# A change to a kernel

A Trainium2 kernel in raw Bass. Each change is traced through the code before it is run; then its result is given, and at the end why.

## The inputs

From the reference program:

~~~python
kernel_name = 'mk_conv_seq_d4_conv_nhwc256_r2_e030a0'
~~~

The reference program's inputs, by name, type and shape:

~~~text
x: float32 [4, 64, 128, 128]
L0_conv_w1: float32 [16, 64]
L0_conv_bn1_gamma: float32 [16]
L0_conv_bn1_beta: float32 [16]
L0_conv_bn1_mean: float32 [16]
L0_conv_bn1_var: float32 [16]
L0_conv_x_min: float32 [16, 4]
L0_conv_x_max: float32 [16, 4]
L0_conv_y_min: float32 [16, 4]
L0_conv_y_max: float32 [16, 4]
L0_conv_bn2_gamma: float32 [64]
L0_conv_bn2_beta: float32 [64]
L0_conv_bn2_mean: float32 [64]
L0_conv_bn2_var: float32 [64]
L1_conv_ln1_w: float32 [4, 64]
L1_conv_ln1_b: float32 [4, 64]
L1_conv_ln2_w: float32 [4, 64]
L1_conv_ln2_b: float32 [4, 64]
L1_conv_w1: float32 [4, 2, 64, 64]
L1_conv_w2: float32 [4, 2, 64, 64]
L1_conv_b1: float32 [4, 2, 64]
L1_conv_b2: float32 [4, 2, 64]
L1_conv_mlp_w1: float32 [4, 64, 256]
L1_conv_mlp_b1: float32 [4, 256]
L1_conv_mlp_w2: float32 [4, 256, 64]
L1_conv_mlp_b2: float32 [4, 64]
L2_conv_w1: float32 [16, 64]
L2_conv_bn1_gamma: float32 [16]
L2_conv_bn1_beta: float32 [16]
L2_conv_bn1_mean: float32 [16]
L2_conv_bn1_var: float32 [16]
L2_conv_x_min: float32 [16, 4]
L2_conv_x_max: float32 [16, 4]
L2_conv_y_min: float32 [16, 4]
L2_conv_y_max: float32 [16, 4]
L2_conv_bn2_gamma: float32 [64]
L2_conv_bn2_beta: float32 [64]
L2_conv_bn2_mean: float32 [64]
L2_conv_bn2_var: float32 [64]
L3_conv_w1: float32 [16, 64]
L3_conv_bn1_gamma: float32 [16]
L3_conv_bn1_beta: float32 [16]
L3_conv_bn1_mean: float32 [16]
L3_conv_bn1_var: float32 [16]
L3_conv_x_min: float32 [16, 4]
L3_conv_x_max: float32 [16, 4]
L3_conv_y_min: float32 [16, 4]
L3_conv_y_max: float32 [16, 4]
L3_conv_bn2_gamma: float32 [64]
L3_conv_bn2_beta: float32 [64]
L3_conv_bn2_mean: float32 [64]
L3_conv_bn2_var: float32 [64]
~~~

## The kernel

This version passes the check below. Parts that the changes do not touch are left out, as marked.

~~~python
from contextlib import ExitStack
import numpy as np
import concourse.bass as bass
from concourse import mybir
F32 = mybir.dt.float32
F16 = mybir.dt.float16
I32 = mybir.dt.int32
ALU = mybir.AluOpType
ACT = mybir.ActivationFunctionType
AX = mybir.AxisListType
P = 128
B, C = 4, 64
NB = 4
K = C // NB
HALF = P // 2
L = 4
HID = 256
HC = HID // P
KW = P // 2 + 1
THR = 0.01
BANK = 512
# ... lines 22 to 24 left out
U_CHUNKS = U_ROWS * P // BANK
# ... lines 26 to 32 left out
def constants():
# ... lines 34 to 39 left out
    turn = 2 * np.pi * (np.outer(n, n) % P) / P
    out[DFT_H] = np.cos(turn)
    out[DFT_H][HALF + 1:] = -np.sin(turn[HALF + 1:])
    out[DFT_HI] = np.cos(turn)
    out[DFT_HI][:, HALF + 1:] = np.sin(turn[:, HALF + 1:])
    out[DFT_W][:, :KW] = np.cos(turn[:, :KW]) / P
    out[DFT_W][:, KW:] = -np.sin(turn[:, 1:KW - 1]) / P
    real = 2 * np.cos(turn[:KW]) / P
    real[0], real[HALF] = 1 / P, np.cos(turn[HALF]) / P
    imag = -2 * np.sin(turn[1:HALF]) / P
# ... lines 50 to 69 left out
def box_layer(nc, layer, const, w, turns, src, dst, zd, s_par, s_z_out):
    tag = f"box{layer}"
    par_before, z_before = layer * 16 * N_PAR, layer * 16 * UNITS // 4
    with ExitStack() as ctx:
        def sb(name, shape):
            return ctx.enter_context(nc.sbuf_tensor(f"{tag}_{name}", shape, F32))
        def psum(name):
            return ctx.enter_context(nc.psum_tensor(f"{tag}_{name}", [P, BANK], F32))
# ... lines 78 to 81 left out
        delta, ident = sb("delta", [P, 2, P]), sb("ident", [P, P])
# ... lines 83 to 93 left out
        zs = sb("zs", [P, 4, BANK])
# ... lines 95 to 133 left out
        with nc.Block() as block:
            @block.sync
            def _(sp):
                def load_unit(t):
# ... lines 138 to 140 left out
                    sp.dma_start(xc[0:C, t % RING, :].rearrange("c (p q) -> c p q", q=P),
                                 src["half"](b, 0)[:, j * U_ROWS:(j + 1) * U_ROWS, :]).then_inc(s_unit[t % RING], 16)
# ... lines 143 to 178 left out
            def _(pool):
# ... lines 180 to 183 left out
                par += [(delta[:, 0, :], const[DELTA_Z]), (delta[:, 1, :], const[DELTA]), (ident[:], const[IDENT])]
# ... lines 185 to 192 left out
                def make_raw(i, u):
                    if not is_first_group(i):
                        pool.wait_ge(s_taps, i * 3 + u - 2)
                    for axis in range(2):
                        e = edges[:, axis, :, bass.ds((i * 3 + u) * NB, NB)]
                        d = delta[:, axis, None, None, :].broadcast_to([P, 2, NB, P])
                        ins = nc.gpsimd.tensor_tensor(raw[:, u, 2 * axis:2 * axis + 2], d,
                                                      e[:, :, :, None].broadcast_to([P, 2, NB, P]), ALU.add)
# ... lines 201 to 216 left out
            def _(dve):
# ... lines 218 to 234 left out
                V.tensor_scalar(inv1[:], bn1r[:, 1, :], BN1_EPS, None, ALU.add).then_inc(s_var1, 1)
# ... lines 236 to 242 left out
                V.tensor_scalar(inv1c[:], bn1c[:, 0:1], BN1_EPS, None, ALU.add).then_inc(s_var, 1)
# ... lines 244 to 248 left out
                def second_bn():
                    dve.wait_ge(s_par, par_before + 16 * N_PAR)
                    V.tensor_scalar(t2[:, 0, :], bn2[:, 3, :], BN2_EPS, None, ALU.add).then_inc(s_var, 1)
# ... lines 252 to 264 left out
                for t in range(0, UNITS, 2):
# ... lines 266 to 268 left out
                    V.tensor_scalar(zs[:, t % 4, :], banks[z_banks[t % 4]][:], bias1[:, 1:2], None, ALU.add
# ... lines 270 to 280 left out
                def group(i):
                    for l in range(steps(i)):
# ... lines 283 to 288 left out
                        V.tensor_tensor(summed[:, l % 2], pre[:, l % 2], res, ALU.add).then_inc(s_sum, 1)
# ... lines 290 to 294 left out
            def _(act):
# ... lines 296 to 299 left out
                def load_upper(t):
# ... lines 301 to 303 left out
                    act.dma_start(xc[C:P, t % RING, :].rearrange("c (p q) -> c p q", q=P),
                                  src["half"](b, 1)[:, j * U_ROWS:(j + 1) * U_ROWS, :]).then_inc(s_unit[t % RING], 16)
# ... lines 306 to 349 left out
            def _(pe):
                pe.wait_ge(s_w1, 2)
                for t in range(UNITS):
# ... lines 353 to 355 left out
                    for j in range(U_CHUNKS):
                        mm = nc.tensor.matmul(banks[z_banks[t % 4]][j * 2 * K:(j + 1) * 2 * K, :], w1bd[:],
                                              xc[:, t % RING, j * BANK:(j + 1) * BANK], start=True, stop=True)
                    mm.then_inc(s_z_mm, 1)
# ... lines 360 to 372 left out
                def second(i, l):
# ... lines 374 to 379 left out
                    if turns:
                        for j in range(NB):
                            nc.tensor.transpose(banks[5 + l % 3][:, j * P:(j + 1) * P], x[:, u, b, j, :], ident[:])
                    pe.wait_ge(s_h1, i * GROUP_STEPS + l + 1)
                    for j in range(NB):
                        h, t = half1[:, l % 2, j, :], taps[:, u, 1, j, :]
                        mm = nc.tensor.matmul(banks[2 + l % 3][:, j * P:(j + 1) * P], t if turns else h,
                                              h if turns else t, start=True, stop=True)
                    mm.then_inc(s_f2, 1)
# ... lines 389 to 400 left out
def box_rows(nc, layer, const, w, src, dst, zd, s_par, s_z_out):
# ... lines 402 to 404 left out
    with ExitStack() as ctx:
        def sb(name, shape):
            return ctx.enter_context(nc.sbuf_tensor(f"{tag}_{name}", shape, F32))
        def psum(name):
            return ctx.enter_context(nc.psum_tensor(f"{tag}_{name}", [P, BANK], F32))
# ... lines 410 to 413 left out
        delta, ident = sb("delta", [P, 2, P]), sb("ident", [P, P])
# ... lines 415 to 428 left out
        work = sb("work", [P, 12, BANK])
        rows = work[:, 0:8].rearrange("p (t j) q -> p t j q", t=2)
# ... lines 431 to 437 left out
        s_turn, s_rows_dve, s_rows_act = sem("turn"), sem("rows_dve"), sem("rows_act")
# ... lines 439 to 445 left out
        with nc.Block() as block:
# ... lines 447 to 473 left out
            def _(pool):
# ... lines 475 to 478 left out
                par += [(delta[:, 0, :], const[DELTA_Z1]), (delta[:, 1, :], const[DELTA]), (ident[:], const[IDENT])]
# ... lines 480 to 487 left out
                def make_raw(k):
                    if k >= 2:
                        pool.wait_ge(s_taps, k - 1)
                    for axis in range(2):
                        e = edges[:, axis, :, k * NB:(k + 1) * NB]
                        d = delta[:, axis, None, None, :].broadcast_to([P, 2, NB, P])
                        ins = nc.gpsimd.tensor_tensor(raw[:, k % 2, 2 * axis:2 * axis + 2], d,
                                                      e[:, :, :, None].broadcast_to([P, 2, NB, P]), ALU.add)
# ... lines 496 to 506 left out
            def _(dve):
# ... lines 508 to 522 left out
                V.tensor_scalar(inv1[:], bn1r[:, 1, :], BN1_EPS, None, ALU.add).then_inc(s_var1, 1)
# ... lines 524 to 530 left out
                V.tensor_scalar(inv1c[:], bn1c[:, 0:1], BN1_EPS, None, ALU.add).then_inc(s_var, 1)
# ... lines 532 to 536 left out
                def second_bn():
                    dve.wait_ge(s_par, par_before + 16 * N_PAR)
                    V.tensor_scalar(t2[:, 0, :], bn2[:, 3, :], BN2_EPS, None, ALU.add).then_inc(s_var, 1)
# ... lines 540 to 550 left out
                def z_out(t):
# ... lines 552 to 554 left out
                    V.tensor_scalar(zs[:, t % 4], banks[z_banks[t % 2]][:], bias1[:, 1:2], None, ALU.add
# ... lines 556 to 558 left out
                for t in range(UNITS + 1):
                    if t < UNITS:
                        for j in (1, 3):
# ... lines 562 to 564 left out
                            V.tensor_copy(rows[:, t % 2, j], banks[turn_banks[j]][:]).then_inc(s_rows_dve, 1)
# ... lines 566 to 574 left out
                for s in range(STEPS):
# ... lines 576 to 578 left out
                    V.tensor_tensor(summed[:, s % 2], pre[:, s % 2], res, ALU.add).then_inc(s_sum, 1)
# ... lines 580 to 583 left out
            def _(act):
# ... lines 585 to 601 left out
                for t in range(UNITS + 1):
                    if t < UNITS:
                        for j in (0, 2):
# ... lines 605 to 607 left out
                            nc.scalar.activation(rows[:, t % 2, j], banks[turn_banks[j]][:], ACT.Copy
# ... lines 609 to 635 left out
            def _(pe):
                pe.wait_ge(s_par, par_before + 16 * N_PAR)
                pe.wait_ge(s_w1, 2)
                for t in range(UNITS + 1):
                    if t < UNITS:
                        b, g = divmod(t, UNITS // B)
                        pe.wait_ge(s_image[t], 16)
                        for j in range(4):
                            if t >= 1:
                                pe.wait_ge((s_rows_act, s_rows_dve)[j % 2], 2 * t - 1 + j // 2)
                            for r in range(4):
                                h = 32 * g + 8 * j + 2 * r
                                mm = nc.tensor.transpose(banks[turn_banks[j]][:, r * P:(r + 1) * P],
                                                         x[:, b, h:h + 2].rearrange("p h c -> p (h c)"), ident[:])
                            mm.then_inc(s_turn, 1)
                    u = t - 1
                    if u >= 0:
# ... lines 653 to 656 left out
                        for j in range(4):
                            mm = nc.tensor.matmul(banks[z_banks[u % 2]][j * 2 * K:(j + 1) * 2 * K, :], w1bd[:],
                                                  rows[:, u % 2, j], start=True, stop=True)
                        mm.then_inc(s_z_mm, 1)
# ... lines 661 to 669 left out
                def second(s):
# ... lines 671 to 677 left out
                    for j in range(NB):
                        mm = nc.tensor.matmul(banks[2 + s % 3][:, j * P:(j + 1) * P], taps[:, k % 3, 1, j, :],
                                              half1[:, s % 2, j, :], start=True, stop=True)
                    mm.then_inc(s_f2, 1)
# ... lines 682 to 686 left out
        clear(nc, [s_par1, s_par_c, s_var1, s_sqrt1, s_w1, s_bias1, s_step, s_sqrt, s_var, s_turn, s_rows_dve, s_rows_act,
                   s_z_mm, s_z_dve, s_z_act] + s_image + s_z_ld
                  + [s_raw, s_clip, s_taps, s_bn2, s_f1, s_h1, s_f2, s_pre, s_sum, s_relu] + s_out)
        nc.all_engine_barrier()
GROUPS_K = (K + 2) // 3
GROUP_STEPS = 3 * B
N_PAR = 4 + 4 + 3
N_CHUNK = 17
GROUPS = C // 4
HB = 8
BLOCKS = P // HB
SH = 2 * HB
LOADS = 4
INVERSES = HALF // HB
SETS = 4
RUNS = B * L
SQ = 1
N_WLOAD = 22
RSQRT_GUESS = 0x5F3759DF
CUBIC = 3.0 / 8.0
ROOT_STEPS = 12
def image_of(n):
    return n // 8 * 2 + n % 2
def layer_of(n):
    return n // 2 % L
def fresh(n):
    return n < 0 or layer_of(n) == L - 1
# ... lines 714 to 722 stand in the diff
    if slot <= SPECTRUM_SLOT:
        return U_FORWARD + 4 * (slot - FORWARD_SLOT)
    if slot <= BACKWARD_SLOT:
        return min(U_SPECTRUM + slot - SPECTRUM_SLOT, U_BACKWARD)
    if slot <= NEXT_SLOTS[0]:
        return U_BACKWARD + 4 * (slot - BACKWARD_SLOT)
    return U_NEXT + sum(slot > s for s in NEXT_SLOTS)
def parts_in(q, s):
    return range(parts_before(4 * q + s), parts_before(4 * q + s + 1))
def chunk(i):
    return 1 if i == 0 else 4
def first_kw(i):
    return HALF if i == 0 else 4 * (i - 1)
def strip_row(k, u):
    return 112 - SH * k if u else SH * k
def block_row(q):
    return strip_row(q // 4, q // 2 % 2) + q % 2 * HB
def strip_pieces(k, u):
    if not u:
        return [(0, SH * k, SH)]
    return [(0, 113 - SH * k, SH)] if k else [(0, 113, SH - 1), (SH - 1, HALF, 1)]
def has_second(number):
    return 0 <= number < SETS * RUNS
def has_first(number):
    return 0 <= number < SETS * RUNS
FIRST_ROOT, END_ROOT = -7, SETS * RUNS - 1
def strips_of(r):
# ... lines 750 to 754 left out
def strips_at(n, q):
    r = SETS * n + (q + 2) // 4
    lag = (1 - q) % 4
    return [(r, kind, u) for kind, u, at in strips_of(r) if at == lag] if FIRST_ROOT <= r < END_ROOT else []
def squares_before(r, kind=None, u=None):
    n = sum(len(strips_of(m)) for m in range(FIRST_ROOT, r))
    return n if kind is None else n + [(k, v) for k, v, _ in strips_of(r)].index((kind, u))
def root_step(nc, dve, step, n, view, j):
    V = nc.vector
# ... lines 764 to 768 left out
    elif j == 1:
        ins = V.scalar_tensor_tensor(out=v, in0=total_sq, scalar=1.0 / C, in1=v, op0=ALU.mult, op1=ALU.add)
    elif j == 2:
        ins = V.tensor_scalar(v, v, 0.0, LN_EPS, ALU.max, ALU.add)
    elif j == 3:
        ins = V.tensor_scalar(r.bitcast(I32), v.bitcast(I32), 1, None, ALU.logical_shift_right)
    elif j == 4:
        ins = V.tensor_scalar(r.bitcast(I32), r.bitcast(I32), -1.0, float(RSQRT_GUESS), ALU.mult, ALU.add)
# ... lines 777 to 780 left out
    elif j == 7:
        ins = V.scalar_tensor_tensor(out=total, in0=total, scalar=-10.0 / 3.0, in1=total, op0=ALU.add, op1=ALU.mult)
    elif j == 8:
        ins = V.scalar_tensor_tensor(out=r, in0=total, scalar=5.0, in1=r, op0=ALU.add, op1=ALU.mult)
    elif j == 10:
        ins = V.scalar_tensor_tensor(out=total, in0=total, scalar=-0.5 * CUBIC ** 3, in1=v, op0=ALU.mult, op1=ALU.mult)
    else:
        ins = V.scalar_tensor_tensor(out=r, in0=total, scalar=1.5 * CUBIC, in1=r, op0=ALU.add, op1=ALU.mult)
    n[0] += 1
    return ins.then_inc(step, 1)
def afno_layers(nc, const, w, src, dst):
    with ExitStack() as ctx:
# ... lines 793 to 798 left out
        def psum(name, cols=BANK):
            return ctx.enter_context(nc.psum_tensor(f"a_{name}", [P, cols], F32))
        sems = []
        wide = psum("wide", 2 * BANK)
        turned, result = psum("turned"), psum("result")
# ... lines 804 to 808 left out
        hidden = sb("hidden", [P, 2, HC, 2 * BANK])
        delta = sb("delta", [P, BANK])
        y2, yc = sb("y2", [P, 2, BANK]), sb("yc", [P, 2, BANK])
        sq = sb("sq", [P, SQ, SH, C])
        odd = sb("odd", [P, HB, C])
        upper = sb("upper", [P, C, SH])
        stage = sb("stage", [P, 2, SH, C])
        xf = sb("xf", [P, BANK])
        o1 = sb("o1", [P, BANK])
# ... lines 818 to 821 left out
        ident, dft_w, dft_h, dft_hi, idft_e, idft_o, sym_e, sym_o = (
            sb(n, [P, P]) for n in ("ident", "dft_w", "dft_h", "dft_hi", "idft_e", "idft_o", "sym_e", "sym_o"))
# ... lines 824 to 826 left out
        up_fold, up_b, up_b2 = sb("up_fold", [P, L, HID]), sb("up_b", [P, L, HC]), sb("up_b2", [P, L, HC])
        down, down_b = sb("down", [P, L, HC, C]), sb("down_b", [P, L])
        ln1, ln2 = sb("ln1", [P, L, 2]), sb("ln2", [P, L, 2])
        room = hidden[:].rearrange("p r j q -> p (r j q)")
# ... lines 831 to 840 left out
        s_sq, s_sq_read, s_root, s_y, s_fold = (sem(n) for n in ("sq", "sq_read", "root", "y", "fold"))
# ... lines 842 to 846 left out
        s_y2, s_tr, s_yc, s_up, s_hid, s_down, s_delta, s_back, s_res = (
            sem(n) for n in ("y2", "tr", "yc", "up", "hid", "down", "delta", "back", "res"))
        def four(a):
            return a.rearrange("p (a b) -> p a b", a=4)
        def rows(a):
            return a.rearrange("p (h c) -> p h c", c=C)
# ... lines 853 to 857 left out
        def strip_of(n, k, u):
            row = strip_row(k, u)
            return stage[:, u] if fresh(n) else x[:, row:row + SH]
# ... lines 861 to 867 left out
        def periods():
            for n in range(-2, RUNS + 1):
                for q in range(BLOCKS if n < RUNS else 2):
                    yield n, q
        def parts(n, q, s, inverse, forward, spectrum, backward):
            for u in parts_in(q, s):
                if u < U_FORWARD:
                    if 0 <= n < RUNS:
                        inverse(n, INVERSES // 2 + u)
                elif 0 <= n + 1 < RUNS:
                    if u < U_SPECTRUM:
                        forward(n + 1, u - U_FORWARD)
                    elif u < U_BACKWARD:
                        spectrum(n + 1, u - U_SPECTRUM)
                    elif u < U_NEXT:
                        backward(n + 1, u - U_BACKWARD)
                    else:
                        inverse(n + 1, u - U_NEXT)
        with nc.Block() as block:
            @block.sync
            def _(sp):
# ... lines 889 to 894 left out
                def spill(n, k, u):
                    row = strip_row(k, u)
                    sp.wait_ge(s_res, BLOCKS * n + 4 * k + 2 * u + 2)
                    for a, h, m in strip_pieces(k, u):
                        sp.dma_start(dst[image_of(n)][:, h:h + m], x[:, row + a:row + a + m]
# ... lines 900 to 904 left out
                def reload(n, k, u):
                    row = strip_row(k, u)
# ... lines 907 to 912 left out
                    for a, h, m in strip_pieces(k, u):
                        sp.dma_start(x[:, row + a:row + a + m], dst[image_of(n)][:, h:h + m]
                                     ).then_inc(s_reload[2 * k + u], 16)
                load_raw(-2)
                for t, i in ((ident, IDENT), (dft_w, DFT_W), (dft_h, DFT_H), (dft_hi, DFT_HI), (idft_e, IDFT_E),
# ... lines 918 to 920 left out
                for n, q in periods():
                    if q == 0 and n >= 0 and n + 2 < RUNS and fresh(n):
                        load_raw(n)
                    if q % 4 == 3 and 0 <= n < RUNS:
                        spill(n, q // 4, 0)
                    if q % 4 == 3 and n + 2 < RUNS and fresh(n):
                        store_stage(n, q // 4, 0)
                    if q % 4 == 3:
                        m, k = (n, q // 4 - 1) if q >= 4 else (n - 1, SETS - 1)
                        if 0 <= m + 1 < RUNS:
                            for u in range(2):
                                reload(m + 1, k, u)
                    if q % 4 == 0:
                        m, k = (n, q // 4 - 1) if q else (n - 1, SETS - 1)
                        if -2 <= m and m + 2 < RUNS and fresh(m):
                            store_stage(m, k, 1)
                    if q % 4 == 1:
                        m, k = (n, q // 4 - 1) if q > 1 else (n - 1, SETS - 1)
                        if 0 <= m < RUNS:
                            spill(m, k, 1)
                for k in range(SETS):
                    for u in range(2):
                        sp.wait_ge(s_spill[2 * k + u], spilled(k, u, RUNS - 1))
            @block.gpsimd
            def _(pool):
                G = nc.gpsimd
                def inverse(n, j):
                    pool.wait_ge(s_odd, INVERSES * n + j + 1)
                    pool.wait_ge(s_even, INVERSES * n + j + 1)
                    lo, m = 120 - HB * j, HB if j else HB - 1
                    if j == 0:
                        G.tensor_tensor(x[:, P - 1:P], x[:, P - 1:P], odd[:, HB - 1:HB], ALU.add)
# ... lines 953 to 955 left out
                def normalise(i):
                    if i % 4 == 0:
                        pool.wait_ge(s_root, i // 4 - 1 - FIRST_ROOT + 1)
                    if i >= 2:
                        pool.wait_ge(s_tr, i - 1)
                    row, r = block_row(i % BLOCKS), (i // 4 - 1) % SETS
                    r = stat[:, 3, r, 0, i % 4 * HB:(i % 4 + 1) * HB]
                    G.tensor_tensor(rows(y2[:, i % 2]), x[:, row:row + HB], r[:, :, None].broadcast_to([P, HB, C]),
                                    ALU.mult).then_inc(s_y2, 1)
                def next_y(n, k, u):
                    number = SETS * (n + 2) + k
                    pool.wait_ge(s_root, number - 7 - FIRST_ROOT + 1)
# ... lines 968 to 975 left out
                def fold(n, k, half):
# ... lines 977 to 979 left out
                    if half == 0:
                        pool.wait_ge(s_y, 2 * number + 2)
                        if k == 0:
                            G.tensor_copy(yn[:, :, HALF:HALF + 1], upper[:, :, SH - 1:SH])
                        G.tensor_tensor(yn[:, :, here], yn[:, :, mirrored], upper[:, :, 0:m], ALU.subtract)
                    else:
                        G.tensor_tensor(yn[:, :, mirrored], yn[:, :, mirrored], upper[:, :, 0:m], ALU.add
                                        ).then_inc(s_fold, 1)
                def spectrum(n, t):
                    for j in ((t - 3,) if t < N_CHUNK + 1 else (t - 3, t - 2)):
                        if 0 <= j < N_CHUNK:
                            masked(n, j)
                def masked(n, j):
                    before, mask = N_CHUNK * n, mag[:, j % 2, :, 0]
                    kw, lo = first_kw(j), 1 if j < 2 else 0
                    pool.wait_ge(s_top, 2 * (before + j + 1))
                    if j < 2:
                        ins = G.tensor_tensor(ends[:, 1 - j], o2[:, j % 3, 0], mask[:, 0:1].broadcast_to([P, 2, C]), ALU.mult)
                    if j > 0:
                        for r in range(2):
                            to = slice(r * HALF + kw + lo, r * HALF + kw + 4)
                            ins = G.tensor_tensor(y[n % 2][:, :, to].rearrange("p c k -> p k c"), o2[:, j % 3, lo:4, r],
                                                  mask[:, lo:4], ALU.mult)
                    ins.then_inc(s_masked, 1)
                for n, q in periods():
                    Q = BLOCKS * n + q
                    m, k = (n, q // 4 - 1) if q >= 4 else (n - 1, SETS - 1)
                    comes = -2 <= m and m + 2 < RUNS
                    for s in range(4):
# ... lines 1009 to 1015 stand in the diff
                                fold(m, k, s // 2)
            @block.vector
            def _(dve):
                count = [0]
                V = nc.vector
                for l in range(L):
                    dve.wait_ge(s_w[l], 16 * N_WLOAD)
                    V.tensor_scalar(mix2[C:P, l, 0:C], mix2[C:P, l, 0:C], -1.0, None, ALU.mult)
                    V.tensor_scalar(mix1[C:P, l, 0:C], mix1[C:P, l, 0:C], -1.0, None, ALU.mult).then_inc(s_wscaled, 1)
                    dve.wait_ge(s_wscaled, 2 * l + 1)
                    V.tensor_scalar(mix1_s[:, l], mix1[:, l], ln1[:, l, 0:1], None, ALU.mult)
                    V.tensor_scalar(up_s[:, l], up[:, l], ln2[:, l, 0:1], None, ALU.mult).then_inc(s_wscaled, 1)
                for l in range(L):
                    dve.wait_ge(s_wfold, l + 1)
                    V.tensor_copy(mix1_fold[:, l], bank[l][:, 0:P])
                    V.tensor_copy(up_fold[:, l], bank[l][:, P:P + HID])
                    V.scalar_tensor_tensor(out=mix1_b0[:, l:l + 1], in0=bank[l][:, P + HID:P + HID + 1], scalar=float(P),
                                           in1=mix1_b[:, l:l + 1], op0=ALU.mult, op1=ALU.add)
                    V.tensor_tensor(up_b2[:, l], bank[l][:, P + HID + 1:P + HID + 1 + HC], up_b[:, l], ALU.add
                                    ).then_inc(s_wready, 1)
                def inverse(n, j):
                    ev, od = rows(bank[2 * (j % 2)]), rows(bank[2 * (j % 2) + 1])
                    here, lo, m = slice(HB * j, HB * j + HB), 120 - HB * j, HB if j else HB - 1
                    if j % 2 == 0:
                        for u in range(2):
                            dve.wait_ge(s_reload[j + u], spilled(j // 2, u, n))
                    dve.wait_ge(s_iw, INVERSES * n + j + 1)
                    V.tensor_tensor(x[:, here], ev, x[:, here], ALU.add)
                    V.tensor_tensor(x[:, lo:lo + m], ev[:, ::-1][:, 0:m], x[:, lo:lo + m], ALU.add).then_inc(s_even, 1)
                    dve.wait_ge(s_even, INVERSES * n + j + 1)
                    dve.wait_ge(s_odd, INVERSES * n + j + 1)
                    row = slice(HB * j + HB - m, HB * j + HB)
                    V.tensor_tensor(x[:, row], od[:, 0:m][:, ::-1], x[:, row], ALU.add).then_inc(s_x, 1)
                def forward(n, i):
# ... lines 1050 to 1059 left out
                def spectrum(n, t):
# ... lines 1061 to 1066 left out
                    if 0 <= j < N_CHUNK:
                        k = chunk(j)
                        dve.wait_ge(s_mix2, before + j + 1)
                        if j >= 3:
                            dve.wait_ge(s_masked, before + j - 2)
                        V.tensor_tensor(o2[:, j % 3, 0:k].rearrange("p k r c -> p k (r c)"), four(bank[3])[:, 0:k],
                                        mix2_b[:, layer_of(n), None, :].broadcast_to([P, k, P]), ALU.add
                                        ).then_inc(s_o2, 1)
                    if t == 10:
                        dve.wait_ge(s_sym, n + 1)
                        V.tensor_copy(m1[:, :, 0:KW:KW - 1].rearrange("p c k -> p k c"),
                                      bank[1][:, 0:2 * C].rearrange("p (k c) -> p k c", k=2)).then_inc(s_ends, 1)
                    for j in ((t - 3,) if t < N_CHUNK + 1 else (t - 3, t - 2)):
                        if 0 <= j < N_CHUNK:
                            masks(n, j)
                def masks(n, j):
                    before = N_CHUNK * n
                    k, top = chunk(j), mag[:, j % 2, :, 0]
                    dve.wait_ge(s_mag, before + j + 1)
                    V.tensor_tensor(top[:, 0:k], top[:, 0:k], mag[:, j % 2, 0:k, 1], ALU.max).then_inc(s_top, 1)
                    dve.wait_ge(s_top, 2 * (before + j) + 1)
                    V.tensor_scalar(top[:, 0:k], top[:, 0:k], THR, None, ALU.is_gt).then_inc(s_top, 1)
                def backward(n, i):
                    if i % 2 == 0:
                        dve.wait_ge(s_ih, GROUPS * n + i + 1)
                        V.tensor_copy(iy[:, :, 4 * i:4 * i + 4], four(bank[i % 4]).rearrange("p c h -> p h c")
                                      ).then_inc(s_iy[0], 1)
# ... lines 1094 to 1100 stand in the diff
                        dve.wait_ge((s_x, s_x_up)[u], INVERSES * n + 2 * k + 2)
                        row = strip_row(k, u)
                        strip = x[:, row:row + SH]
                    else:
                        n, k = divmod(r + 7, SETS)
                        n -= 2
                        if fresh(n):
                            dve.wait_ge(s_stage, 2 * (SETS * fresh_count(n) + k) + u + 1)
                        else:
                            dve.wait_ge(s_res, BLOCKS * n + 4 * k + 2 * u + 2)
                        strip = strip_of(n, k, u)
                    i = squares_before(r, kind, u)
                    V.tensor_reduce(stat[:, 0, r % SETS, kind - 1, u * SH:(u + 1) * SH], strip, AX.X, ALU.add)
                    dve.wait_ge(s_sq, i + 1)
                    V.tensor_reduce(stat[:, 1, r % SETS, kind - 1, u * SH:(u + 1) * SH], sq[:, i % SQ], AX.X, ALU.add
                                    ).then_inc(s_sq_read, 1)
                def root(r):
                    lo, hi = 0 if has_second(r + 1) else 1, 2 if has_first(r + 7) else 1
                    dve.wait_ge(s_sq_read, squares_before(r + 1))
                    if has_second(r - 3):
                        dve.wait_ge(s_y2, 4 * (r - 3) + 4)
                    if has_first(r + 3):
                        dve.wait_ge(s_y, 2 * (r + 3) + 2)
                    for j in range(ROOT_STEPS):
                        root_step(nc, dve, s_step, count, lambda p: stat[:, p, r % SETS, lo:hi, :], j)
                    dve.wait_ge(s_step, count[0])
                    dve.sem_inc(s_root, 1)
                for n, q in periods():
                    Q, r = BLOCKS * n + q, SETS * n + q // 4
# ... lines 1130 to 1142 stand in the diff
                count = [0]
                with nc.allow_non_contiguous_dma("small weights"):
                    act.dma_start(centre, const[CENTRE]).then_inc(s_const, 16)
                    for l in range(L):
                        loads = []
                        for t, n in ((mix1, "w1"), (mix2, "w2")):
                            for i in range(2):
                                for j in range(2):
                                    loads.append((t[i * C:(i + 1) * C, l, j * C:(j + 1) * C], w[n][l, (i + j) % 2]))
                        for t, n in ((ln1, "ln1"), (ln2, "ln2")):
                            for i in range(2):
                                loads.append((t[i * C:(i + 1) * C, l, 0:1], w[n + "_w"][l].rearrange("(c a) -> c a", a=1)))
                            loads.append((t[0:C, l, 1:2], w[n + "_b"][l].rearrange("(c a) -> c a", a=1)))
                        loads.append((mix1_b[:, l:l + 1], w["b1"][l].rearrange("r (c a) -> (r c) a", a=1)))
                        loads.append((mix2_b[:, l], w["b2"][l].rearrange("r c -> (r c)").partition_broadcast(P)))
                        for i in range(2):
                            loads.append((up[i * C:(i + 1) * C, l], w["mlp_w1"][l]))
                        loads.append((up_b[:, l], w["mlp_b1"][l].rearrange("(j p) -> p j", p=P)))
                        loads.append((down[:, l], w["mlp_w2"][l].rearrange("(j p) c -> p j c", p=P)))
                        for i in range(2):
                            loads.append((down_b[i * C:(i + 1) * C, l:l + 1], w["mlp_b2"][l].rearrange("(c a) -> c a", a=1)))
                        assert len(loads) == N_WLOAD
                        for o, i in loads:
                            act.dma_start(o, i).then_inc(s_w[l], 16)
                def inverse(n, j):
                    act.wait_ge(s_iw, INVERSES * n + j + 1)
                    act.wait_ge(s_x_up, INVERSES * n + j)
                    A(odd[:].rearrange("p h c -> p (h c)"), bank[2 * (j % 2) + 1][:], ACT.Copy).then_inc(s_odd, 1)
                def forward(n, i):
# ... lines 1172 to 1177 left out
                def spectrum(n, t):
# ... lines 1179 to 1209 left out
                def backward(n, i):
# ... lines 1211 to 1214 left out
                def gelu(i, j):
                    l = layer_of(i // BLOCKS)
                    act.wait_ge(s_up, HC * i + j + 1)
                    if j == 0 and i >= 2:
                        act.wait_ge(s_down, i - 1)
                    A(hidden[:, i % 2, j], wide[:], ACT.Gelu, bias=up_b2[:, l, j:j + 1]).then_inc(s_hid, 1)
                def operand(i):
                    act.wait_ge(s_tr, i + 1)
                    if i >= 2:
                        act.wait_ge(s_up, HC * (i - 1))
                    A(yc[:, i % 2], turned[:], ACT.Copy).then_inc(s_yc, 1)
                def mlp_delta(i):
                    l = layer_of(i // BLOCKS)
                    act.wait_ge(s_down, i + 1)
                    if i >= 1:
                        act.wait_ge(s_back, i)
                    A(delta[:], result[:], ACT.Identity, bias=down_b[:, l:l + 1]).then_inc(s_delta, 1)
                def square(r, kind, u):
                    if kind == 1:
                        n, k = divmod(r + 1, SETS)
                        act.wait_ge((s_x, s_x_up)[u], INVERSES * n + 2 * k + 2)
                        row = strip_row(k, u)
                        strip = x[:, row:row + SH]
                    else:
                        n, k = divmod(r + 7, SETS)
                        n -= 2
                        if fresh(n):
                            act.wait_ge(s_stage, 2 * (SETS * fresh_count(n) + k) + u + 1)
                        else:
                            act.wait_ge(s_res, BLOCKS * n + 4 * k + 2 * u + 2)
                        strip = strip_of(n, k, u)
                    i = squares_before(r, kind, u)
                    if i >= SQ:
                        act.wait_ge(s_sq_read, i - SQ + 1)
                    A(sq[:, i % SQ], strip, ACT.Square).then_inc(s_sq, 1)
                def fill_stage(n, k, u):
                    number = SETS * (n + 2) + k
                    if k == 0:
                        act.wait_ge(s_raw[n % 2], 16 * LOADS * (fresh_count(n) // 2 + 1))
                    if number:
                        act.wait_ge(s_y, 2 * number - 2 + u + 1)
                    if fresh_count(n) or k:
                        act.wait_ge(s_stage_out[u], staged(k - 1, u, n) if k else 16 * (SETS + u) * fresh_count(n))
                    for a, h, m in strip_pieces(k, u):
                        ins = A(stage[:, u, a:a + m], y[n % 2][:, :, h:h + m].rearrange("p c h -> p h c"), ACT.Copy)
                    ins.then_inc(s_stage, 1)
# ... lines 1261 to 1277 stand in the diff
                    parts(n, q, 2, inverse, forward, spectrum, backward)
                    if 0 <= Q - 1 < BLOCKS * RUNS:
                        mlp_delta(Q - 1)
                    parts(n, q, 2, other, other, magnitude, other)
                    parts(n, q, 3, inverse, forward, spectrum, backward)
                    parts(n, q, 3, other, other, magnitude, other)
                    if q % 4 == 0:
                        m, k = (n, q // 4 - 1) if q else (n - 1, SETS - 1)
                        if -2 <= m and m + 2 < RUNS and fresh(m):
                            fill_stage(m, k, 1)
            @block.tensor
            def _(pe):
                M = nc.tensor.matmul
                pe.wait_ge(s_const, 16 * 9)
                for l in range(L):
                    pe.wait_ge(s_wscaled, 2 * l + 2)
                    M(bank[l][:, 0:P], centre, mix1_s[:, l], start=True, stop=True)
                    M(bank[l][:, P:P + HID], centre, up_s[:, l], start=True, stop=True)
                    M(bank[l][:, P + HID:P + HID + 1], mix1[0:C, l], ln1[0:C, l, 1:2], start=True, stop=True)
                    for j in range(HC):
                        mm = M(bank[l][:, P + HID + 1 + j:P + HID + 2 + j], up[0:C, l, j * P:(j + 1) * P], ln2[0:C, l, 1:2],
                               start=True, stop=True)
                    mm.then_inc(s_wfold, 1)
                def inverse(n, j):
                    if j == 0:
                        pe.wait_ge(s_iy[0], GROUPS // 2 * (n + 1))
                        pe.wait_ge(s_iy[1], GROUPS // 2 * (n + 1))
# ... lines 1305 to 1307 left out
                    low = P - HB - HB * j + 1
                    M(ev[:], idft_e[:], iy[:, HB * j:HB * j + HB], start=True, stop=True)
                    if j == 0:
                        M(od[:, (HB - 1) * C:], idft_e[:], iy[:, HALF:HALF + 1], start=True, stop=True)
                    high = min(low + HB, P)
                    M(od[:, 0:(high - low) * C], idft_o[:], iy[:, low:high], start=True, stop=True).then_inc(s_iw, 1)
                def forward(n, i):
# ... lines 1315 to 1324 left out
                    for c in range(4):
                        mm = M(bank[i % 4][:, c * P:(c + 1) * P], y[n % 2][:, 4 * i + c, :], dft_w[:], start=True, stop=True)
                    mm.then_inc(s_fw, 1)
                def spectrum(n, t):
                    before, l = N_CHUNK * n, layer_of(n)
                    j = t - 2
                    if 0 <= j < N_CHUNK:
# ... lines 1332 to 1334 left out
                        for k in range(chunk(j)):
                            mm = M(bank[3][:, k * P:(k + 1) * P], o1[:, k * P:(k + 1) * P], mix2[:, l],
                                   start=True, stop=True)
                        mm.then_inc(s_mix2, 1)
                    j = t - 1
                    if 0 <= j < N_CHUNK:
# ... lines 1341 to 1344 left out
                        M(bank[2][:, 0:cols], mix1_fold[:, l], xf[:, 0:cols], start=True, stop=True).then_inc(s_mix1, 1)
                    if t < N_CHUNK:
# ... lines 1347 to 1349 left out
                            pe.wait_ge(s_zero, 2 * n + 2)
                        else:
                            pe.wait_ge(s_xf, before + t)
                        for k in range(chunk(t)):
                            mm = M(bank[0][:, k * P:(k + 1) * P], g[:, first_kw(t) + k].rearrange("p r c -> p (r c)"),
                                   dft_h[:], start=True, stop=True)
                        mm.then_inc(s_fh, 1)
                    if t == 8:
                        pe.wait_ge(s_masked, before + 2)
                        M(bank[1][:, 0:2 * C], sym_e[:], ends[:, :, 0, :], start=True, stop=False)
                        M(bank[1][:, 0:2 * C], sym_o[:], ends[:, :, 1, :], start=False, stop=True).then_inc(s_sym, 1)
                def backward(n, i):
                    if i == 0:
                        pe.wait_ge(s_masked, N_CHUNK * (n + 1))
                        pe.wait_ge(s_ends, n + 1)
                    if i >= 4:
                        pe.wait_ge(s_iy[i % 2], GROUPS // 2 * n + i // 2 - 1)
                    for c in range(4):
                        mm = M(bank[i % 4][:, c * P:(c + 1) * P], y[n % 2][:, 4 * i + c, :], dft_hi[:], start=True, stop=True)
                    mm.then_inc(s_ih, 1)
                def mlp_up(i, j):
                    l = layer_of(i // BLOCKS)
                    pe.wait_ge(s_yc, i + 1)
                    if i or j:
                        pe.wait_ge(s_hid, HC * i + j)
                    for half in range(2):
                        cs = slice(half * C, (half + 1) * C)
# ... lines 1377 to 1403 stand in the diff
                    mlp = 0 <= Q < BLOCKS * RUNS
                    if mlp:
                        mlp_up(Q, 0)
# ... lines 1407 to 1420 stand in the diff
LAYER_INPUTS = {
    "L0_conv": ["w1", "bn1_gamma", "bn1_beta", "bn1_mean", "bn1_var", "x_min", "x_max", "y_min", "y_max",
                "bn2_gamma", "bn2_beta", "bn2_mean", "bn2_var"],
    "L1_conv": ["ln1_w", "ln1_b", "ln2_w", "ln2_b", "w1", "w2", "b1", "b2", "mlp_w1", "mlp_b1", "mlp_w2", "mlp_b2"],
}
LAYER_INPUTS["L2_conv"] = LAYER_INPUTS["L3_conv"] = LAYER_INPUTS["L0_conv"]
def build(nc, ins, out):
    const = ins["constants"]
    part = {t: {n: ins[f"{t}_{n}"] for n in names} for t, names in LAYER_INPUTS.items()}
    def scratch(name, shape):
        return nc.dram_tensor(name, shape, F32, kind="Internal").ap()
    turned = [scratch(f"turned{i}", [B, P, C, P]) for i in range(3)]
    rows = scratch("rows", [B, P, P, C])
    z = [scratch(f"z{i}", [B, K, P, P]) for i in range(3)]
    x = ins["x"]
    def edges(w, p, q):
        return w | {"p_max": w[p + "_max"], "p_min": w[p + "_min"], "q_max": w[q + "_max"], "q_min": w[q + "_min"]}
    def from_turned(t):
        return {"pcq": lambda b: t[b], "half": lambda b, h: t[b, h * HALF:(h + 1) * HALF].rearrange("w c h -> c w h")}
    with nc.semaphore("par") as s_par, ExitStack() as ctx:
        s_z_out = [ctx.enter_context(nc.semaphore(f"z_out{i}")) for i in range(4)]
        box_layer(nc, 0, const, edges(part["L0_conv"], "x", "y"), True,
                  {"pcq": lambda b: x[b].rearrange("c h w -> h c w"), "half": lambda b, h: x[b, :, h * HALF:(h + 1) * HALF]},
                  lambda b: turned[0][b], z[0], s_par, s_z_out)
        afno_layers(nc, const, part["L1_conv"], turned[0], rows)
        box_rows(nc, 1, const, edges(part["L2_conv"], "x", "y"), lambda b: rows[b], lambda b: turned[2][b], z[1],
                 s_par, s_z_out)
        box_layer(nc, 2, const, edges(part["L3_conv"], "y", "x"), True, from_turned(turned[2]),
# ... lines 1449 to 1462 left out
~~~

## The check

Each version is built for the chip and then run in the instruction-level simulator with its race detector on. The run must end, and the outputs must be finite and agree with the reference within bounds. A version can fail by a data race, a semaphore race, a deadlock, NaN or inf, wrong values, a read of memory that it has not written, or a refusal by the build. The simulator fills memory that was never written with NaN and refuses most reads of bytes that still belong to an earlier tile.

## Change 1, to the kernel above

~~~diff
--- before.py
+++ after.py
@@ -714,9 +714,9 @@
 def fresh_count(n):
     return sum(fresh(m) for m in range(-2, n) if m + 2 < RUNS)
 U_INVERSE, U_FORWARD, U_SPECTRUM, U_BACKWARD, U_NEXT, U_END = 0, 4, 20, 39, 55, 59
-REST_SLOTS = (5, 7, 17, 18)
-FORWARD_SLOT, SPECTRUM_SLOT, BACKWARD_SLOT = 19, 23, 43
-NEXT_SLOTS = (47, 48, 51, 53)
+REST_SLOTS = (3, 9, 17, 18)
+FORWARD_SLOT, SPECTRUM_SLOT, BACKWARD_SLOT = 19, 23, 44
+NEXT_SLOTS = (48, 49, 53, 57)
 def parts_before(slot):
     if slot <= FORWARD_SLOT:
         return sum(slot > s for s in REST_SLOTS)
@@ -1009,7 +1009,8 @@
                         parts(n, q, s, inverse, other, spectrum, other)
                         if s == 0 and 0 <= Q + 2 < BLOCKS * RUNS:
                             normalise(Q + 2)
-                        if s in (0, 2) and comes:
+                        late = 1 if q == 10 else 0
+                        if s - late in (0, 2) and comes:
                             if q % 4 == 2:
                                 next_y(m, k, s // 2)
                             if q % 4 == 3:
@@ -1094,7 +1095,7 @@
                 def residual(i):
                     row = block_row(i % BLOCKS)
                     dve.wait_ge(s_back, i + 1)
-                    V.tensor_tensor(x[:, row:row + HB], rows(result), x[:, row:row + HB], ALU.add).then_inc(s_res, 1)
+                    V.tensor_tensor(x[:, row:row + HB], rows(turned), x[:, row:row + HB], ALU.add).then_inc(s_res, 1)
                 def sum_up(r, kind, u):
                     if kind == 1:
                         n, k = divmod(r + 1, SETS)
@@ -1130,13 +1131,13 @@
                     parts(n, q, 0, inverse, forward, spectrum, backward)
                     if 0 <= Q - 2 < BLOCKS * RUNS:
                         residual(Q - 2)
-                    parts(n, q, 1, inverse, forward, spectrum, backward)
-                    for strip in strips_at(n, q):
-                        sum_up(*strip)
-                    if q % 4 == 1 and FIRST_ROOT <= r < END_ROOT:
-                        root(r)
-                    for s in range(2, 4):
+                    for s in range(1, 4):
                         parts(n, q, s, inverse, forward, spectrum, backward)
+                        if s == (3 if q == 5 else 1):
+                            for strip in strips_at(n, q):
+                                sum_up(*strip)
+                            if q % 4 == 1 and FIRST_ROOT <= r < END_ROOT:
+                                root(r)
             @block.scalar
             def _(act):
                 A = nc.scalar.activation
@@ -1261,17 +1262,17 @@
                 for n, q in periods():
                     Q = BLOCKS * n + q
                     mlp = 0 <= Q < BLOCKS * RUNS
+                    if 0 <= Q + 1 < BLOCKS * RUNS:
+                        operand(Q + 1)
                     if mlp:
                         gelu(Q, 0)
                     if q % 4 == 3 and n + 2 < RUNS and fresh(n):
                         fill_stage(n, q // 4, 0)
                     parts(n, q, 0, inverse, forward, spectrum, backward)
-                    if 0 <= Q + 1 < BLOCKS * RUNS:
-                        operand(Q + 1)
                     parts(n, q, 0, other, other, magnitude, other)
+                    parts(n, q, 1, inverse, forward, spectrum, backward)
                     for strip in strips_at(n, q):
                         square(*strip)
-                    parts(n, q, 1, inverse, forward, spectrum, backward)
                     if mlp:
                         gelu(Q, 1)
                     parts(n, q, 1, other, other, magnitude, other)
@@ -1377,27 +1378,32 @@
                         mm = M(wide[:, half * BANK:(half + 1) * BANK], up_fold[cs, l, j * P:(j + 1) * P], yc[cs, i % 2],
                                start=True, stop=True)
                     mm.then_inc(s_up, 1)
-                def mlp_down(i):
+                def mlp_down(i, j):
                     l = layer_of(i // BLOCKS)
-                    pe.wait_ge(s_hid, HC * (i + 1))
+                    pe.wait_ge(s_hid, HC * i + j + 1)
                     if i:
-                        pe.wait_ge(s_res, i)
-                    for j in range(HC):
-                        for half in range(2):
-                            mm = M(result[half * C:(half + 1) * C, :], down[:, l, j, :],
-                                   hidden[:, i % 2, j, half * BANK:(half + 1) * BANK], start=j == 0, stop=j == HC - 1)
-                    mm.then_inc(s_down, 1)
+                        pe.wait_ge(s_delta, i)
+                    for half in range(2):
+                        mm = M(result[half * C:(half + 1) * C, :], down[:, l, j, :],
+                               hidden[:, i % 2, j, half * BANK:(half + 1) * BANK], start=j == 0, stop=j == HC - 1)
+                    if j == HC - 1:
+                        mm.then_inc(s_down, 1)
                 def turn(i):
                     pe.wait_ge(s_y2, i + 1)
                     if i:
                         pe.wait_ge(s_yc, i)
+                    if i >= 4:
+                        pe.wait_ge(s_res, i - 3)
                     for h in range(HB // 2):
                         mm = nc.tensor.transpose(turned[:, h * P:(h + 1) * P], y2[:, i % 2, h * P:(h + 1) * P], ident[:])
                     mm.then_inc(s_tr, 1)
                 def turn_back(i):
                     pe.wait_ge(s_delta, i + 1)
+                    pe.wait_ge(s_yc, min(i + 4, BLOCKS * RUNS))
+                    if i + 4 > BLOCKS * RUNS:
+                        pe.wait_ge(s_res, i)
                     for k in range(HB // 2):
-                        mm = nc.tensor.transpose(result[:, k * P:(k + 1) * P], delta[:, k * P:(k + 1) * P], ident[:])
+                        mm = nc.tensor.transpose(turned[:, k * P:(k + 1) * P], delta[:, k * P:(k + 1) * P], ident[:])
                     mm.then_inc(s_back, 1)
                 for n, q in periods():
                     Q = BLOCKS * n + q
@@ -1407,14 +1413,16 @@
                     parts(n, q, 0, inverse, forward, spectrum, backward)
                     if 0 <= Q - 2 < BLOCKS * RUNS:
                         turn_back(Q - 2)
-                    if 0 <= Q + 1 < BLOCKS * RUNS:
-                        turn(Q + 1)
+                    if 0 <= Q - 1 < BLOCKS * RUNS:
+                        mlp_down(Q - 1, 0)
                     parts(n, q, 1, inverse, forward, spectrum, backward)
                     if mlp:
                         mlp_up(Q, 1)
                     parts(n, q, 2, inverse, forward, spectrum, backward)
                     if 0 <= Q - 1 < BLOCKS * RUNS:
-                        mlp_down(Q - 1)
+                        mlp_down(Q - 1, 1)
+                    if 0 <= Q + 2 < BLOCKS * RUNS:
+                        turn(Q + 2)
                     parts(n, q, 3, inverse, forward, spectrum, backward)
         clear(nc, sems)
         nc.all_engine_barrier()
~~~

### Trace

1. Hunks in order.
 - Slot constants: `REST_SLOTS`, `BACKWARD_SLOT` and `NEXT_SLOTS` move units between periods.
 - Pool: at q == 10, `next_y` runs at s = 1, 3.
 - DVE `residual` reads `turned`, not `result`.
 - DVE: `sum_up`/`root` run after part 1, or after part 3 at q == 5.
 - ACT: `operand(Q + 1)` comes first, and `square` follows part 1.
 - PE: `mlp_down` is split by j and waits on `s_delta`. `turn` waits on `s_res`. `turn_back` writes `turned` and waits on `s_yc`.
 - PE order: `turn(Q + 2)` comes late in the period, and `mlp_down(Q - 1, 0)` sits after `turn_back`.

2. Unit arithmetic. `parts_before(19)` is 4 and `parts_before(23)` is 20. Slots 42 to 44 give min(..., 39) = 39, and slot 48 gives 39 + 4*4 = 55. Then 49 gives 56, 50 gives 57, 54 gives 58 and 58 gives 59. Rest units 0..3 fall in slots 3, 9, 17 and 18. Every unit is issued once, in the old order, on every engine.

3. Is `turned` safe between `turn` and `operand`? `turn(i)` runs at period i-2 and waits `s_yc >= i`, so operand(i-1) has been read. `operand(i)` runs at period i-1 and waits `s_tr >= i + 1`. First trips: turn(0) at Q=-2; operand(0) and turn(1) at Q=-1; operand(1), mlp_up(0,0) and turn(2) at Q=0. Closed.

4. Does `turn_back(i)` overwrite an unread transpose? It runs at period i+2. The last PE write to `turned` was turn(i+3), at the end of period i+1. The wait `s_yc >= i+4` means operand(i+3) is done. That operand is the first ACT work of period i+2 and needs turn(i+3), already issued, and `s_up >= 2(i+2)`, from the previous period. No cycle.

5. Does `turn(i+4)` overwrite what `residual(i)` reads? It waits `s_res >= i + 1`, so residuals 0..i are complete. For i=0: turn_back(0) at Q=2, residual(0) on DVE at Q=2 part 0, then turn(4) at the end of Q=2. turn(3) has no such wait, but no turn_back has run by then. Middle, Q=100: turn_back(98) needs s_yc 102 = operand(101); turn(102) needs s_res 99 = residual(98).

6. Tail, with 16*16 = 256 blocks. turn(255) at Q=253 waits s_res 252. turn_back(252) at Q=254 waits s_yc 256. turn_back(253) takes the extra branch, `s_res >= 253`, because no turn lies between. turn_back(255) runs at Q=257, which is n=16, q=1, inside `periods()`, and waits s_res 255. Every write to the bank is covered.

7. PSUM collision on `turned`: residual(i) on DVE follows turn_back(i), hence operand(i+3). operand(i+4) follows turn(i+4), hence residual(i). The two readers never overlap, as the Trainium skill's PSUM page requires even of two reads.

8. `result` now has PE writes and the ACT `mlp_delta` read only. `mlp_down(i, 0)` waits `s_delta >= i`, so delta i-1 has been read. `mlp_delta(i)` waits `s_down >= i + 1`, raised only at j == 1. Between the two j halves, PE writes `wide` and possibly `bank`, not `result`. The halves start at partitions 0 and 64, so `start` clears separate quadrants (the PSUM page gives the zero region as bank × quadrants written). The group survives being interleaved.

9. `hidden`: mlp_down(i,0) needs s_hid 2i+1 = gelu(i,0). The overwrite by gelu(i+2,0) waits s_down i+1. `wide`: mlp_up(Q,1) waits s_hid 2Q+1, which gelu(Q,0) gives before ACT part 0. `delta`: `s_back >= i` guards it. `yc[i % 2]`: s_up 2(i-1) covers both mlp_up(i-2). `y2`: normalise(i) waits s_tr i-1, which turn(i-2) raised at period i-4, before normalise at i-2. All hold.

10. Can late `turn(Q + 2)` stall PE? It needs s_y2 Q+3, from normalise(Q+2) in Pool part 0 of Q. At Q=4m+2 that normalise needs root m, issued by DVE in period 4m+1. At q=5 it is at the end of that period, still before q=6. PE part 3 waits for Pool work that only needs part-0 results. No cycle.

11. Square against the moved inverse slots. Kind 1 with k=2 (root at q=5) needs inverse j=5, now slot 9 = q 2 part 1. The earliest lag-3 period is q=2, and `square` and `sum_up` both follow part 1. For k=1, j=3 is slot 57 = q 14 part 1, and lag 3 of the root at q=1 is q=14. For k=3, slot 18 = q 4 precedes q=6. For k=0, j=1 moves from slot 48 (q 12 part 0) to 49 (q 12 part 1). The passing code could not square it before q=12 without blocking ACT before its own inverse, so q=12 remains the earliest, and the square now follows part 1. Moving `square` after part 1 is what makes these fit.

12. The q == 5 delay: SQ is 1, so a second square in the same period would wait for a `sum_up` that now follows DVE slots 22 and 23. `strips_of` is left out, so the count at lag 0 is not printed. Kind 2 u=1 must be there: it needs residual 16n+4k+3, done at q=5. Its square needs only earlier `s_sq_read` values and that residual from DVE part 0. With one strip, ACT proceeds to forward part 2, PE follows, and DVE reaches part 3. Two strips would leave DVE forward 12..15 with ACT's slot-21 drains already issued, since part 1 precedes `square`. Whether DVE's spectrum step 0 waits on PE is in omitted lines. This stays a residual risk, with nothing printed showing a cycle.

13. Pool at q == 10: s-1 in (0,2) gives s=1 and 3, and s//2 gives 0 and 1, so both halves are still issued. `fold` follows at q=11. number = 4(n+2)+1 needs s_root 4n+10, which is root 4n+2 at q=9. reload k=1 is issued at q=11, and its consumer, inverse j=2, is at slot 53. Its waits are partly omitted, but the issue order is unchanged.

14. Earlier slot 3 (was 5) for inverse j=4: it needs reload k=2, issued at q=15 of the run before. Its strip was last updated by residuals at q ≤ 13, spilled by q=13 and read by next_y at q=14. The wait on `s_reload` protects the read. reload k=3 at q=3 precedes slot 17.

15. `root` rewrites stat slot r%4 only after s_y2 4(r-3)+4. The delayed root at q=5 precedes the sums of q=6. Operands are legal: DVE has one PSUM input, and `turned` is one F32 bank, as `result` is.

16. Weighing: the riskiest new access is the shared `turned` bank. It is closed by `pe.wait_ge(s_yc, min(i + 4, BLOCKS * RUNS))`, `pe.wait_ge(s_res, i - 3)` and the tail wait `pe.wait_ge(s_res, i)`. What remains is a possible deadlock around q=5, in lines not printed. The forecast is a pass.

Verdict before the run: it passes the check (chance of passing: 86 in 100).

### Result

The version passed the check. It also gave the right result on a Trainium2 chip.

## Why change 1 passed

A near version deadlocked:

~~~text
DeadlockException: Deadlock detected!
simulate(): machine quiescent with 26 timeline(s) still parked — deadlock:
  core 0 I-13030: parked on SemWait { wait: SyncWait { sync_type: semaphore, id: 206, ant_name: Some("a_x"), wait_mode: sem_ge_imm, wait_value: Some(2), wait_reg: None }, receive_overhead_ns: 4 }
  core 0 I-20682: parked on SemWait { wait: SyncWait { sync_type: semaphore, id: 206, ant_name: Some("a_x"), wait_mode: sem_ge_imm, wait_value: Some(2), wait_reg: None }, receive_overhead_ns: 29 }
[cut]
~~~

From that version to this one:

~~~diff
--- before.py
+++ after.py
@@ -1271,7 +1271,7 @@
                     parts(n, q, 0, inverse, forward, spectrum, backward)
                     parts(n, q, 0, other, other, magnitude, other)
+                    parts(n, q, 1, inverse, forward, spectrum, backward)
                     for strip in strips_at(n, q):
                         square(*strip)
-                    parts(n, q, 1, inverse, forward, spectrum, backward)
                     if mlp:
                         gelu(Q, 1)
~~~

The weakest place was ACT's order at q == 12. The new `NEXT_SLOTS = (48, 49, 53, 57)` puts `inverse(n + 1, 1)` in slot 49, which is part 1 of q == 12. For n + 1 = 0, DVE's `inverse(0, 1)` waits `s_odd >= 2`, which ACT's own `inverse(0, 1)` raises, and only then makes `s_x` 2. `square` of kind 1, k = 0, u = 0 waits `s_x >= 0 + 0 + 2`.

The near version differs only in issuing `square(*strip)` before ACT's part 1. ACT then waits for `s_x` 2 while its own later `inverse` must raise `s_odd`. The message fits: waits on `a_x` for value 2. The parked ids carry no engine names, so the ACT `square` is likely one of them; the other is not identified. The lags in `strips_of` are left out, but this cycle needs the strip at q == 12. There `parts(n, q, 1, inverse, ...)` now precedes `square` and breaks it. In the earlier kernel the unit sat in slot 48, part 0, before `square`. The deciding rule is from the code: an engine must issue its share of a producer before its own wait on the result.

The shared `turned` bank is kept by the `s_yc` and `s_res` waits in `turn_back` and `turn`.

The trace in hindsight. Step 11 decided it: it placed j = 1 in slot 49 and said moving `square` after part 1 "is what makes these fit", which the near version confirms. Steps 3 to 7 closed the `turned` bank correctly. Step 10 is false in "Pool work that only needs part-0 results": `normalise(Q + 2)` at Q = 4m+2 waits `s_root >= m + 8` and `s_tr >= 4m + 3`, both from earlier periods, so its conclusion stands. Step 12 rested on left-out `strips_of` and DVE spectrum lines, and step 13 partly on left-out waits; the pass shows no deadlock from the q == 5 delay.

To carry over. When a work unit moves to a later slot, check on each engine that its own share of that unit is issued before any wait there on the unit's final semaphore.
